# A change to a kernel

A Trainium2 kernel in raw Bass. Each change is traced through the code before it is run; then its result is given, and at the end why.

## The inputs

The reference program's inputs, by name, type and shape:

~~~text
L0_attn_x: float32 [16, 256, 128]
L0_attn_W_attn: float32 [128, 384]
L0_attn_b_attn: float32 [384]
L0_attn_W_proj: float32 [128, 128]
L0_attn_b_proj: float32 [128]
L0_attn_bias_table: float32 [32, 16]
L0_ffn_base_w: float32 [128, 128]
L0_ffn_base_b: float32 [128]
L0_ffn_lora_A: float32 [128, 8]
L0_ffn_lora_B: float32 [8, 8, 128]
L0_ffn_router_w: float32 [8, 128]
L0_ffn_router_b: float32 [8]
L1_attn_Wq: float32 [512, 128]
L1_attn_Wk: float32 [512, 128]
L1_attn_Wv: float32 [1024, 128]
L1_attn_Wg: float32 [1024, 128]
L1_attn_Wo: float32 [128, 1024]
L1_attn_gn_weight: float32 [1024]
L1_attn_gn_bias: float32 [1024]
L1_ffn_router_w: float32 [16, 128]
L1_ffn_bias: float32 [16]
L1_ffn_gate_w: float32 [16, 128, 128]
L1_ffn_up_w: float32 [16, 128, 128]
L1_ffn_down_w: float32 [16, 128, 128]
L1_ffn_sh_gate_w: float32 [128, 256]
L1_ffn_sh_up_w: float32 [128, 256]
L1_ffn_sh_down_w: float32 [256, 128]
~~~

## The kernel

This version passes the check below. Parts that the changes do not touch are left out, as marked.

~~~python
from contextlib import ExitStack
import concourse.bass as bass
from concourse import mybir
P = 128
F32 = mybir.dt.float32
F32R = mybir.dt.float32r
BF16 = mybir.dt.bfloat16
ALU = mybir.AluOpType
ACT = mybir.ActivationFunctionType
AX = mybir.AxisListType
BATCHES, T, C = 16, 256, 128
TILES = BATCHES * T // P
# ... lines 13 to 15 left out
GROUPS = TILES // GROUP
GT = GROUP * P
# ... lines 18 to 60 left out
def ffn_lora_phase(nc, tag, banks, used, x_res, ident, neg_half, w, background, x_first=None, x_rest=None, split=None):
    U = 4
    with ExitStack() as ctx:
        def sb(name, shape, dt=F32):
            return ctx.enter_context(nc.sbuf_tensor(f"{tag}_{name}", shape, dt))
        bank = bank_taker(banks)
        def sem(name):
            return new_sem(nc, used, f"{tag}_{name}")
# ... lines 69 to 95 left out
        def count(it, u, back=0):
            return it * U + (u + 1 - back)
        def wait_free(engine, semaphore, value):
            if not isinstance(value, int) or value > 0:
                engine.wait_ge(semaphore, value)
# ... lines 101 to 108 left out
        def _(dve):
            for p in range(2):
                dve.memset(om[:, p, :, LORA_ROWS:], 1.0).then_inc(ones_ready, 1)
            def layernorm(it, u):
# ... lines 113 to 124 left out
            def normalise(it, u):
# ... lines 126 to 159 left out
            def residual(it, u):
# ... lines 161 to 163 left out
            software_pipeline(dve, GROUPS // U, U, [
                (3, normalise), (2, router_shift), (4, layernorm), (2, gates), (0, residual)])
# ... lines 166 to 207 left out
        def _(act):
            def copy_xT(it, u):
# ... lines 210 to 212 left out
            def exponent(it, u):
# ... lines 214 to 219 left out
            software_pipeline(act, GROUPS // U, U, [
                (2, exponent), (3, copy_xT), (1, copy_omT)] + beside(act, 0))
# ... lines 222 to 244 left out
        self.last = [self.first[s] + (1 if b < BASE else 0) for s, b in enumerate(blocks)]
# ... lines 246 to 339 left out
def moe_route(nc, tag, banks, used, x_res, ident, neg_half, w, slots, places, background):
    I32 = mybir.dt.int32
    with ExitStack() as ctx:
        def sb(name, shape, dt=F32):
            return ctx.enter_context(nc.sbuf_tensor(f"{tag}_{name}", shape, dt))
        bank = bank_taker(banks)
        def sem(name):
            return new_sem(nc, used, f"{tag}_{name}")
# ... lines 348 to 354 left out
        x_hi = sb("x_hi", [P, GROUPS, GT], F32R)
# ... lines 356 to 403 left out
        def wait_free(engine, semaphore, value):
            if value > 0:
                engine.wait_ge(semaphore, value)
# ... lines 407 to 412 left out
        def _(dve):
            dve.memset(masked[:, :, MOE_E:], PAD).then_inc(pads_set, 1)
            dve.memset(wanted[:, :, MOE_K:], PAD).then_inc(pads_set, 1)
            def layernorm(g):
# ... lines 417 to 428 left out
            def split_x(g):
                dve.wait_ge(x_hi_ready, g + 1)
                dve.tensor_tensor(x_lo[:, g, :], ps_t[:, g % 2, :], x_hi[:, g, :].bitcast(F32), ALU.subtract).then_inc(x_split, 1)
            def topk_ops(s):
# ... lines 433 to 446 left out
                return [
                    lambda: dve.tensor_scalar(exp_l[:, :, :], exp_l[:, :, :], 1.0, None, ALU.add),
                    lambda: dve.reciprocal(score[:, :, :], exp_l[:, :, :]),
                    lambda: dve.tensor_tensor(biased[:, :, :], score[:, :, :], w["bias"][:, :].unsqueeze(1).to_broadcast([P, SEG, MOE_E]), ALU.add),
# ... lines 451 to 530 left out
            layernorm(0)
            for g in range(GROUPS):
                if g + 1 < GROUPS:
                    layernorm(g + 1)
# ... lines 535 to 578 left out
        def _(act):
            def normalise(g):
                act.wait_ge(shift_done, g + 1)
                for j in range(g * GROUP, (g + 1) * GROUP):
                    last = act.activation(rows[:, j, 0:C], x_res[:, j, :], ACT.Identity, bias=shift[:, j:j + 1], scale=rstd[:, j:j + 1])
                last.then_inc(xn_ready, 1)
            def copy_x_hi(g):
                act.wait_ge(xn_transposed, g + 1)
                act.copy(x_hi[:, g, :], ps_t[:, g % 2, :]).then_inc(x_hi_ready, 1)
# ... lines 588 to 591 left out
            def sigmoid(s):
                act.wait_ge(logits_transposed, (s + 1) * SEG // GROUP)
                wait_free(act, topk_step, (s - 1) * 24 + 2)
                act.activation(exp_l[:, :, :], ps_logit(s), ACT.Exp, scale=-1.0).then_inc(score_ready, 1)
# ... lines 596 to 608 left out
            normalise(0)
            for g in range(GROUPS):
                if g + 1 < GROUPS:
                    normalise(g + 1)
# ... lines 613 to 623 left out
        def _(pe):
# ... lines 625 to 630 left out
            def router(g):
# ... lines 632 to 635 left out
                pe.matmul(out, r_hi, x_hi[:, g, :], start=True, stop=False)
                pe.matmul(out, r_hi, x_lo[:, g, :], start=False, stop=False)
                pe.matmul(out, r_lo, x_hi[:, g, :], start=False, stop=True).then_inc(routed, 1)
# ... lines 639 to 658 left out
            def gate_up(t):
                hi, lo = (part[:, t // GROUP, t % GROUP * P:(t % GROUP + 1) * P] for part in (x_hi, x_lo))
                w_hi, w_lo = (part[:, :] for part in w["shared_up"])
# ... lines 662 to 664 left out
                pe.matmul(out, hi, w_lo, start=False, stop=False)
# ... lines 666 to 706 left out
def moe_blocks(nc, tag, banks, used, ident, w, slots, y_rows, places, order, back_first, split):
    I32 = mybir.dt.int32
    RB, RX, RY = 8, 3, 3
    ORDER, UNIT_OF, FIRST_UNIT, LAST_UNIT = order.blocks, order.unit_of, order.first, order.last
    UNITS, SEQ = len(UNIT_OF), len(ORDER)
    with ExitStack() as ctx:
        def sb(name, shape, dt=F32):
            return ctx.enter_context(nc.sbuf_tensor(f"{tag}_{name}", shape, dt))
        bank = bank_taker(banks)
        def sem(name):
            return new_sem(nc, used, f"{tag}_{name}")
        taken = sb("taken", [P, RB, ROW])
        x_hi = sb("block_x_hi", [P, RX, P], F32R)
# ... lines 720 to 734 left out
        def wait_free(engine, semaphore, value):
            if value > 0:
                engine.wait_ge(semaphore, value)
# ... lines 738 to 747 left out
        def _(dve):
            def split_x(s):
                dve.wait_ge(x_hi_ready, s + 1)
                dve.tensor_tensor(x_lo[:, s % RX, :], ps_x, x_hi[:, s % RX, :].bitcast(F32), ALU.subtract).then_inc(x_split, 1)
# ... lines 752 to 810 left out
        def _(act):
            def copy_x_hi(s):
# ... lines 813 to 815 left out
                act.copy(x_hi[:, s % RX, :], ps_x).then_inc(x_hi_ready, 1)
# ... lines 817 to 841 left out
        def _(pe):
# ... lines 843 to 846 left out
            def gate_up(k, at):
                s, i = UNIT_OF[k][0], k % 2
                hi, lo = x_hi[:, s % RX, :], x_lo[:, s % RX, :]
                if k == FIRST_UNIT[s]:
                    pe.wait_ge(x_split, s + 1)
                for out, (w_hi, w_lo), free, ready in ((ps_h[:, i, :], w["gate"], gated_ready, h_ready), (ps_u[:, i, :], w["up"], act_ready, u_ready)):
                    wait_free(pe, free, k - 1)
                    pe.matmul(out, hi, w_hi[:, bass.ds(at, HALF)], start=True, stop=False)
                    pe.matmul(out, hi, w_lo[:, bass.ds(at, HALF)], start=False, stop=False)
# ... lines 856 to 890 left out
FRONT_SEGMENTS = ((0, 10), (10, 12), (22, 10))
FRONT_MOST = max(n for _, n in FRONT_SEGMENTS)
class RouteFront:
    RANK_AT, ROW_AT, OPS = 27, 27, 32
    def __init__(self, nc, ctx, used, tag, x_res, ident, neg_half, w, slots):
        def sb(name, shape, dt=F32):
            return ctx.enter_context(nc.sbuf_tensor(f"{tag}_{name}", shape, dt))
        def sem(name):
            return new_sem(nc, used, f"{tag}_{name}")
# ... lines 900 to 906 left out
        self.x_hi = sb("x_hi", [P, T], F32R)
# ... lines 908 to 971 left out
    def normalise(self, pool, q):
# ... lines 973 to 983 left out
    def copy_hi(self, act, q, ps):
# ... lines 985 to 987 left out
        act.copy(self.x_hi[:, :], ps[:, 0:T]).then_inc(self.x_hi_ready, 1)
    def split(self, dve, q, ps):
        dve.wait_ge(self.x_hi_ready, q + 1)
        dve.tensor_tensor(self.x_lo[:, :], ps[:, 0:T], self.x_hi[:, :].bitcast(F32), ALU.subtract).then_inc(self.x_split, 1)
    def router(self, pe, q, ps):
        r_hi, r_lo = self.w["router"]
        pe.wait_ge(self.x_split, q + 1)
        for j in range(BATCH_TILES):
            hi, lo = self.x_hi[:, j * P:(j + 1) * P], self.x_lo[:, j * P:(j + 1) * P]
# ... lines 997 to 1008 left out
    def sigmoid(self, act, s):
# ... lines 1010 to 1013 left out
        act.activation(self.exp_l[:, 0:n, :], self.logits[:, s % 2, 0:n, :], ACT.Exp, scale=-1.0).then_inc(self.score_ready, 1)
    def choice_ops(self, dve, s, ps):
# ... lines 1016 to 1041 left out
        return [
            lambda: dve.tensor_scalar(exp_l, exp_l, 1.0, None, ALU.add),
            lambda: dve.reciprocal(score, exp_l),
            lambda: dve.tensor_tensor(biased, score, w["bias"][:, :].unsqueeze(1).to_broadcast([P, n, MOE_E]), ALU.add),
# ... lines 1046 to 1051 left out
            lambda: dve.tensor_tensor(by_group(tied), by_group(tied), w["before"][:, :].unsqueeze(1).to_broadcast([P, n, MOE_G * MOE_G]), ALU.mult),
# ... lines 1053 to 1098 left out
        before, ones = self.w["rank"][:, 0:P], self.w["rank"][:, P:]
# ... lines 1100 to 1119 left out
def moe_tail_phase(nc, tag, banks, used, x_res, ident, w, front, slots, out_rows, stored):
    order = SPREAD_ORDER
    I32 = mybir.dt.int32
    RB, RX, RY = 8, 3, 3
    ORDER, UNIT_OF, FIRST_UNIT, LAST_UNIT = order.blocks, order.unit_of, order.first, order.last
    UNITS, SEQ = len(UNIT_OF), len(ORDER)
    LAST = len(FRONT_SEGMENTS) - 1
    RANK_TILE = 13
    with ExitStack() as ctx:
        def sb(name, shape, dt=F32):
            return ctx.enter_context(nc.sbuf_tensor(f"{tag}_{name}", shape, dt))
        def sem(name):
            return new_sem(nc, used, f"{tag}_{name}")
        places = Places(nc, ctx, used, tag, w)
        x_hi = sb("x_hi", [P, 2, GT], F32R)
# ... lines 1135 to 1161 left out
        def wait_free(engine, semaphore, value):
            if value > 0:
                engine.wait_ge(semaphore, value)
# ... lines 1165 to 1179 left out
        def _(dve):
            def split_x(g):
                dve.wait_ge(x_hi_ready, g + 1)
                dve.tensor_tensor(x_lo[:, g % 2, :], ps_t, x_hi[:, g % 2, :].bitcast(F32), ALU.subtract).then_inc(x_split, 1)
# ... lines 1184 to 1191 left out
            def count_tokens(counts):
                dve.wait_ge(front.chain, (LAST + 1) * front.OPS)
# ... lines 1194 to 1197 left out
            for t in range(TILES):
# ... lines 1199 to 1206 left out
                if 4 <= t < RANK_TILE:
                    front.choose(dve, LAST, (t - 4) * 4, min((t - 3) * 4, front.ROW_AT))
                elif t == RANK_TILE:
                    front.choose(dve, LAST, front.ROW_AT, front.OPS, ps_rank)
# ... lines 1211 to 1256 left out
        def _(pool):
            front.inverse_std(pool, BATCHES - 1)
            front.normalise(pool, BATCHES - 1)
            for t in range(FRONT_BEHIND, FRONT_SEGMENTS[LAST][0]):
                front.scatter(pool, t)
            front.await_rows(pool, LAST)
            for t in range(FRONT_SEGMENTS[LAST][0], TILES):
# ... lines 1264 to 1282 left out
        def _(act):
            def copy_x_hi(g):
                act.wait_ge(xn_transposed, g + 1)
                wait_free(act, hu_ready, (g - 1) * GROUP)
                act.copy(x_hi[:, g % 2, :], ps_t).then_inc(x_hi_ready, 1)
# ... lines 1288 to 1296 left out
            for t in range(TILES):
# ... lines 1298 to 1303 left out
                if t == 3:
                    front.copy_logits(act, BATCHES - 1, ps_front)
                    front.sigmoid(act, LAST)
# ... lines 1307 to 1340 left out
        def _(pe):
# ... lines 1342 to 1347 left out
            def gate_up(t):
                g, at = t // GROUP, slice(t % GROUP * P, (t % GROUP + 1) * P)
                hi, lo = x_hi[:, g % 2, at], x_lo[:, g % 2, at]
                w_hi, w_lo = (part[:, :] for part in w["shared_up"])
# ... lines 1352 to 1355 left out
                pe.matmul(out, hi, w_lo, start=False, stop=False)
# ... lines 1357 to 1373 left out
            for t in range(TILES):
# ... lines 1375 to 1385 left out
                if t == RANK_TILE:
                    front.rank(pe, LAST, ps_rank)
# ... lines 1388 to 1400 left out
            def gate_up_block(k, at):
# ... lines 1402 to 1405 left out
                for out, (w_hi, w_lo), free, ready in ((ps_h[:, i, :], w["gate"], block_gated_ready, block_h_ready), (ps_u[:, i, :], w["up"], block_act_ready, block_u_ready)):
                    wait_free(pe, free, k - 1)
                    pe.matmul(out, hi, w_hi[:, bass.ds(at, HALF)], start=True, stop=False)
                    pe.matmul(out, hi, w_lo[:, bass.ds(at, HALF)], start=False, stop=False)
                    pe.matmul(out, lo, w_hi[:, bass.ds(at, HALF)], start=False, stop=True).then_inc(ready, 1)
            def transpose_block_act(k):
                i = k % 2
                pe.wait_ge(block_act_ready, k + 1)
                wait_free(pe, actT_by_act if i == 0 else actT_by_dve, k // 2)
                if k == 0:
                    pe.wait_ge(shared_added, GROUPS)
                for e in range(MOE_EPG):
                    last = pe.transpose(ps_a[:, i, e * P:(e + 1) * P], block_act[:, i, e * P:(e + 1) * P], ident[:, :])
                last.then_inc(block_act_transposed, 1)
            def down_block(k, at):
                s, i = UNIT_OF[k][0], k % 2
                first, final = k == FIRST_UNIT[s], k == LAST_UNIT[s]
                pe.wait_ge(actT_by_act if i == 0 else actT_by_dve, k // 2 + 1)
                if first:
                    wait_free(pe, y_copied, s)
                for e in range(MOE_EPG):
                    last = pe.matmul(ps_y, block_actT[:, i, e * P:(e + 1) * P], w["down"][:, bass.ds(at + e * C, C)],
                                     start=(first and e == 0), stop=(final and e == MOE_EPG - 1))
                last.then_inc(block_down_done, 1)
            columns = {}
            pe.wait_ge(places.placed, places.OPS)
            transpose_block(0)
            for k in range(UNITS + 2):
                if k < UNITS:
                    s, part = UNIT_OF[k]
                    b = ORDER[s]
                    if b < BASE:
                        columns[k] = pe.value_load(places.groups[0:1, part, b:b + 1], min_val=0, max_val=(MOE_G - 1) * HALF)
                    else:
                        columns[k] = NEW_GROUP[b - BASE] * HALF
                    gate_up_block(k, columns[k])
                    if k + 2 in FIRST_UNIT:
                        transpose_block(FIRST_UNIT.index(k + 2))
                if 1 <= k < UNITS + 1:
                    transpose_block_act(k - 1)
                if k >= 2:
                    down_block(k - 2, columns.pop(k - 2))
HEADS = 16
HEAD_D = C // HEADS
HEAD_GROUPS = HEADS // 4
WIDTH = 3 * P
NUM_BUCKETS, MAX_DISTANCE = 32, 128
MASKED = -1.0e30
def attention_phase(nc, tag, banks, used, x_res, ident, neg_half, w, background):
    GU = 2
    U = GU * HEAD_GROUPS
    Z, PR = 8, 8
    SCALE = HEAD_D ** -0.5
    with ExitStack() as ctx:
        def sb(name, shape, dt=F32):
            return ctx.enter_context(nc.sbuf_tensor(f"{tag}_{name}", shape, dt))
        bank = bank_taker(banks)
        def sem(name):
            return new_sem(nc, used, f"{tag}_{name}")
        stats = sb("stats", [P, GU, BATCH_TILES, 6])
        mv = sb("mv", [P, GU, BATCH_TILES, 2])
        var_eps = sb("var_eps", [P, GU, BATCH_TILES])
        rstd = sb("rstd", [P, GU, BATCH_TILES])
        xn = sb("xn", [P, BATCH_TILES, C])
        xnT = sb("xnT", [P, GU, T])
        x_hi, x_lo = sb("x_hi", [P, GU, T], F32R), sb("x_lo", [P, GU, T], F32R)
        v_aug = sb("v_aug", [P, GU, BATCH_TILES, HEADS, 32])
        qk = sb("qk", [P, 2, 2, T])
        z = sb("z", [P, Z, WIDTH])
        top = sb("top", [P, Z, BATCH_TILES])
        prob = sb("prob", [P, PR, WIDTH])
        avT = sb("avT", [P, 2, T])
        inv = sb("inv", [P, 2, BATCH_TILES, 4])
        y = sb("y", [P, BATCH_TILES, C])
        yT = sb("yT", [P, T])
        ps_s, ps_p = bank([P, 4, 512]), bank([P, 2, 512])
        ps_job, ps_attend = bank([P, 2, T]), bank([P, 2, T])
        ps_x = ps_v = ps_yT = ps_out = ps_job[:, 0, :]
        ps_av = ps_attend[:, 0, :]
        ps_heads = ps_attend[:, 1, :].rearrange("p (j i d) -> p j i d", j=BATCH_TILES, d=32)
        stats_done, aggr_done, eps_added, rstd_done, xn_ready = (sem(n) for n in ("stats_done", "aggr_done", "eps_added", "rstd_done", "xn_ready"))
        xn_transposed, xnT_ready, v_projected, v_ready = (sem(n) for n in ("xn_transposed", "xnT_ready", "v_projected", "v_ready"))
        qk_projected, qk_copied = sem("qk_projected"), sem("qk_copied")
        scores_ready, biased_done, shifted0, shifted1 = (sem(n) for n in ("scores_ready", "biased_done", "shifted0", "shifted1"))
        z_transposed, prob_ready, av_done, avT_ready, inv_done, y_ready = (sem(n) for n in ("z_transposed", "prob_ready", "av_done", "avT_ready", "inv_done", "y_ready"))
        heads_transposed = sem("heads_transposed")
        x_hi_ready, x_split, x_biased = sem("x_hi_ready"), sem("x_split"), sem("x_biased")
        y_transposed, yT_ready, out_ready, x_updated = (sem(n) for n in ("y_transposed", "yT_ready", "out_ready", "x_updated"))
        block = ctx.enter_context(nc.Block(no_gpsimd_drain=True))
        QUADS = BATCHES * HEAD_GROUPS
        def quad(it, k, back=0):
            return it * U + (k + 1 - back)
        def head(it, k, i, back=0):
            return (it * U + k) * 4 + (i + 1 - back)
        def seq(it, k, back=0):
            return it * GU + (k // HEAD_GROUPS + 1 - back)
        def wait_free(engine, semaphore, value):
            if not isinstance(value, int) or value > 0:
                engine.wait_ge(semaphore, value)
        def wait_ahead(engine, semaphore, value, most):
            wait_free(engine, semaphore, min(value, most) if isinstance(value, int) else value)
        def per_seq(at, emit):
            def stage(it, k):
                if k % HEAD_GROUPS == at:
                    emit(it, k)
            return stage
        def of_head(i, emit):
            return lambda it, k: emit(it, k, i)
        def x_seq(it, k):
            return x_res[:, bass.ds((it * GU + k // HEAD_GROUPS) * BATCH_TILES, BATCH_TILES), :]
        def slot(k, i):
            return k % 2 * 4 + i
        LAST = HEAD_GROUPS - 1
        @block.sync
        def _(sync):
            background(sync)
        @block.vector
        def _(dve):
            dve.memset(v_aug[:, :, :, :, HEAD_D:HEAD_D + 1], 1.0)
            dve.memset(v_aug[:, :, :, :, HEAD_D + 1:], 0.0)
            def layernorm(it, k):
                p = k // HEAD_GROUPS % GU
                xs = x_seq(it, k)
                for j in range(BATCH_TILES):
                    last = dve.bn_stats(stats[:, p, j, :], xs[:, j, :])
                last.then_inc(stats_done, 1)
                dve.wait_ge(stats_done, seq(it, k))
                dve.nop(nofuse=True)
                for j in range(BATCH_TILES):
                    last = dve.bn_aggr(mv[:, p, j, :], stats[:, p, j, :])
                last.then_inc(aggr_done, 1)
            def normalise(it, k):
                p = k // HEAD_GROUPS % GU
                xs = x_seq(it, k)
                dve.wait_ge(rstd_done, seq(it, k))
                wait_free(dve, xn_transposed, seq(it, k, 1))
                for j in range(BATCH_TILES):
                    last = dve.tensor_scalar(xn[:, j, :], xs[:, j, :], mv[:, p, j, 0:1], rstd[:, p, j:j + 1],
                                             ALU.subtract, ALU.mult)
                last.then_inc(xn_ready, 1)
            def add_v_bias(it, k):
                p = k // HEAD_GROUPS % GU
                dve.wait_ge(v_projected, seq(it, k))
                wait_free(dve, av_done, (it * GU + k // HEAD_GROUPS - 1) * HEAD_GROUPS)
                for j in range(BATCH_TILES):
                    last = dve.tensor_tensor(v_aug[:, p, j, :, 0:HEAD_D],
                                             ps_v[:, j * C:(j + 1) * C].rearrange("p (h d) -> p h d", d=HEAD_D),
                                             w["v_bias"][:, :].rearrange("p (h d) -> p h d", d=HEAD_D), ALU.add)
                last.then_inc(v_ready, 1)
            def bias_and_max(it, k, i):
                h, s = k % HEAD_GROUPS * 4 + i, slot(k, i)
                dve.wait_ge(scores_ready, quad(it, k))
                wait_free(dve, z_transposed, head(it, k, i, Z))
                dve.nop(nofuse=True)
                for j, cols in enumerate((slice(0, P), slice(P, WIDTH))):
                    bias = w["rel_bias"][:, h, P:T] if j == 0 else w["rel_bias"][:, h, :]
                    last = dve.tensor_tensor_reduce(out=z[:, s, cols], in0=ps_s[:, i, cols], in1=bias,
                                                    scale=1.0, scalar=-3.0e38, op0=ALU.add, op1=ALU.max,
                                                    accum_out=top[:, s, j:j + 1])
                last.then_inc(biased_done, 1)
            def divide(it, k):
                r, hg = k % 2, k % HEAD_GROUPS
                dve.wait_ge(heads_transposed, quad(it, k))
                dve.reciprocal(inv[:, r], ps_heads[:, :, :, HEAD_D]).then_inc(inv_done, 1)
                dve.wait_ge(inv_done, quad(it, k))
                if hg == 0:
                    wait_free(dve, y_transposed, seq(it, k, 1))
                dve.tensor_tensor(y[:, :, 4 * hg * HEAD_D:4 * (hg + 1) * HEAD_D].rearrange("p j (i d) -> p j i d", d=HEAD_D),
                                  ps_heads[:, :, :, 0:HEAD_D],
                                  inv[:, r].unsqueeze(3).to_broadcast([P, BATCH_TILES, 4, HEAD_D]), ALU.mult).then_inc(y_ready, 1)
            def residual(it, k):
                dve.wait_ge(out_ready, seq(it, k))
                dve.wait_ge(x_biased, seq(it, k))
                xs = x_seq(it, k).rearrange("p j c -> p (j c)")
                dve.tensor_tensor(xs, ps_out, xs, ALU.add).then_inc(x_updated, 1)
            software_pipeline(dve, BATCHES // GU, U, [
                (2, divide), (0, per_seq(LAST, residual)), (10, per_seq(0, layernorm)), (7, per_seq(0, add_v_bias)),
                (5, of_head(0, bias_and_max)), (9, per_seq(0, normalise)), (5, of_head(1, bias_and_max)),
                (5, of_head(2, bias_and_max)), (5, of_head(3, bias_and_max))])
        @block.gpsimd
        def _(pool):
            def inverse_std(it, k):
                p = k // HEAD_GROUPS % GU
                pool.wait_ge(aggr_done, seq(it, k))
                pool.nop(nofuse=True)
                pool.tensor_scalar(var_eps[:, p, :], mv[:, p, :, 1], LN_EPS, None, ALU.add).then_inc(eps_added, 1)
                pool.wait_ge(eps_added, seq(it, k))
                pool.tensor_tensor(rstd[:, p, :], var_eps[:, p, :], neg_half[:, 0:BATCH_TILES], ALU.pow).then_inc(rstd_done, 1)
            def split_x(it, k):
                p = k // HEAD_GROUPS % GU
                xs = x_seq(it, k)
                pool.wait_ge(x_hi_ready, seq(it, k))
                wait_free(pool, qk_projected, (it * GU + k // HEAD_GROUPS - 1) * HEAD_GROUPS)
                pool.tensor_tensor(x_lo[:, p, :], xnT[:, p, :], x_hi[:, p, :].bitcast(F32), ALU.subtract).then_inc(x_split, 1)
                pool.wait_ge(xn_ready, seq(it, k))
                pool.tensor_tensor(xs, xs, w["proj_bias"][:, :].unsqueeze(1).to_broadcast([P, BATCH_TILES, C]), ALU.add).then_inc(x_biased, 1)
            def shift(it, k, i):
                s = slot(k, i)
                pool.wait_ge(biased_done, head(it, k, i))
                if i % 2 == 1:
                    pool.tensor_tensor(z[:, s, 0:P], top[:, s, 0:1].to_broadcast([P, P]), z[:, s, 0:P], ALU.subtract)
                pool.tensor_tensor(z[:, s, P:WIDTH], top[:, s, 1:2].to_broadcast([P, WIDTH - P]),
                                   z[:, s, P:WIDTH], ALU.subtract).then_inc(shifted1, 1)
            software_pipeline(pool, BATCHES // GU, U, [
                (4, of_head(2, shift)), (4, of_head(3, shift)), (8, per_seq(0, split_x)), (5, of_head(0, shift)),
                (5, of_head(1, shift)), (10, per_seq(0, inverse_std))])
        @block.scalar
        def _(act):
            def copy_xT(it, k):
                p = k // HEAD_GROUPS % GU
                act.wait_ge(xn_transposed, seq(it, k))
                act.copy(xnT[:, p, :], ps_x).then_inc(xnT_ready, 1)
                wait_free(act, qk_projected, (it * GU + k // HEAD_GROUPS - 1) * HEAD_GROUPS)
                act.copy(x_hi[:, p, :], ps_x).then_inc(x_hi_ready, 1)
            def copy_qk(it, k):
                r, hg = k % 2, k % HEAD_GROUPS
                act.wait_ge(qk_projected, quad(it, k))
                wait_free(act, scores_ready, quad(it, k, 2))
                act.activation(qk[:, r, 0, :], ps_job[:, 0, :], ACT.Identity, bias=w["q_bias"][:, hg:hg + 1], scale=SCALE)
                act.activation(qk[:, r, 1, :], ps_job[:, 1, :], ACT.Identity, bias=w["k_bias"][:, hg:hg + 1]).then_inc(qk_copied, 1)
            def shift_tile0(it, k, i):
                s = slot(k, i)
                act.wait_ge(biased_done, head(it, k, i))
                act.activation(z[:, s, 0:P], z[:, s, 0:P], ACT.Identity, bias=top[:, s, 0:1], scale=-1.0).then_inc(shifted0, 1)
            def exponent(it, k, i):
                act.wait_ge(z_transposed, head(it, k, i))
                wait_free(act, av_done, quad(it, k, 2))
                act.activation(prob[:, slot(k, i), :], ps_p[:, i % 2, 0:WIDTH], ACT.Exp, scale=-1.0).then_inc(prob_ready, 1)
            def copy_avT(it, k):
                act.wait_ge(av_done, quad(it, k))
                wait_free(act, heads_transposed, quad(it, k, 2))
                act.copy(avT[:, k % 2, :], ps_av).then_inc(avT_ready, 1)
            def copy_yT(it, k):
                act.wait_ge(y_transposed, seq(it, k))
                wait_free(act, out_ready, seq(it, k, 1))
                act.copy(yT[:, :], ps_yT).then_inc(yT_ready, 1)
            software_pipeline(act, BATCHES // GU, U, [
                (3, of_head(3, exponent)), (8, per_seq(0, copy_xT)), (1, per_seq(LAST, copy_yT)), (4, of_head(2, shift_tile0)),
                (3, copy_avT), (4, of_head(0, exponent)), (4, of_head(1, exponent)), (6, copy_qk), (4, of_head(2, exponent)),
                (5, of_head(0, shift_tile0))])
        @block.tensor
        def _(pe):
            def transpose_x(it, k):
                pe.wait_ge(xn_ready, seq(it, k))
                wait_free(pe, qk_copied, (it * GU + k // HEAD_GROUPS) * HEAD_GROUPS - 2)
                for j in range(BATCH_TILES):
                    last = pe.transpose(ps_x[:, j * P:(j + 1) * P], xn[:, j, :], ident[:, :])
                last.then_inc(xn_transposed, 1)
            def project_v(it, k):
                p = k // HEAD_GROUPS % GU
                pe.wait_ge(x_hi_ready, seq(it, k))
                wait_free(pe, qk_copied, (it * GU + k // HEAD_GROUPS) * HEAD_GROUPS - 1)
                for j in range(BATCH_TILES):
                    last = pe.matmul(ps_v[:, j * C:(j + 1) * C], xnT[:, p, j * P:(j + 1) * P], w["v_w"][:, :], start=True, stop=True)
                last.then_inc(v_projected, 1)
            def project_qk(it, k):
                p, hg = k // HEAD_GROUPS % GU, k % HEAD_GROUPS
                wait_free(pe, qk_copied, quad(it, k, 1))
                if hg == 0:
                    pe.wait_ge(x_split, seq(it, k))
                    pe.wait_ge(v_ready, seq(it, k))
                    wait_free(pe, yT_ready, seq(it, k, 2))
                elif hg == 1:
                    wait_free(pe, x_updated, seq(it, k, 2))
                elif hg == 2:
                    wait_ahead(pe, x_hi_ready, seq(it, k, -1), BATCHES)
                else:
                    wait_ahead(pe, v_ready, seq(it, k, -1), BATCHES)
                for i in range(2):
                    w_hi, w_lo = w["qk_hi"][:, i, hg, :], w["qk_lo"][:, i, hg, :]
                    pe.matmul(ps_job[:, i, :], w_hi, x_hi[:, p, :], start=True, stop=False)
                    pe.matmul(ps_job[:, i, :], w_hi, x_lo[:, p, :], start=False, stop=False)
                    last = pe.matmul(ps_job[:, i, :], w_lo, x_hi[:, p, :], start=False, stop=True)
                last.then_inc(qk_projected, 1)
            def scores(it, k):
                rows = [slice(32 * i, 32 * i + 32) for i in range(4)]
                q, kk = qk[:, k % 2, 0, :], qk[:, k % 2, 1, :]
                pe.wait_ge(qk_copied, quad(it, k))
                wait_free(pe, biased_done, head(it, k, 3, 4))
                for i, at in enumerate(rows):
                    pe.matmul(ps_s[:, i, 0:P], q[at, 0:P], kk[at, 0:P], start=True, stop=True)
                for i, at in enumerate(rows):
                    last = pe.matmul(ps_s[:, i, P:WIDTH], q[at, P:T], kk[at, :], start=True, stop=True)
                last.then_inc(scores_ready, 1)
            def transpose_z(it, k, i):
                s = slot(k, i)
                if i % 2 == 0:
                    pe.wait_ge(shifted0, (it * U + k) * 2 + (i // 2 + 1))
                pe.wait_ge(shifted1, head(it, k, i))
                wait_free(pe, prob_ready, head(it, k, i, 2))
                for j in range(3):
                    last = pe.transpose(ps_p[:, i % 2, j * P:(j + 1) * P], z[:, s, j * P:(j + 1) * P], ident[:, :])
                last.then_inc(z_transposed, 1)
            def attend(it, k):
                p, hg = k // HEAD_GROUPS % GU, k % HEAD_GROUPS
                pe.wait_ge(prob_ready, head(it, k, 3))
                if hg == 0:
                    pe.wait_ge(v_ready, seq(it, k))
                wait_free(pe, y_ready, quad(it, k, 1))
                for i in range(4):
                    pr, rows = prob[:, slot(k, i), :], slice(32 * i, 32 * i + 32)
                    pe.matmul(ps_av[rows, :], v_aug[:, p, 0, 4 * hg + i, :], pr[:, 0:T], start=True, stop=False, skip_group_check=True)
                for i in range(4):
                    pr, rows = prob[:, slot(k, i), :], slice(32 * i, 32 * i + 32)
                    last = pe.matmul(ps_av[rows, P:T], v_aug[:, p, 1, 4 * hg + i, :], pr[:, T:], start=False, stop=True, skip_group_check=True)
                last.then_inc(av_done, 1)
            def transpose_heads(it, k):
                pe.wait_ge(avT_ready, quad(it, k))
                for j in range(BATCH_TILES):
                    last = pe.transpose(ps_heads[:, j].rearrange("p i d -> p (i d)"), avT[:, k % 2, j * P:(j + 1) * P], ident[:, :])
                last.then_inc(heads_transposed, 1)
            def transpose_y(it, k):
                pe.wait_ge(y_ready, quad(it, k))
                wait_ahead(pe, qk_copied, quad(it, k, -4), QUADS)
                wait_free(pe, x_updated, seq(it, k, 1))
                for j in range(BATCH_TILES):
                    last = pe.transpose(ps_yT[:, j * P:(j + 1) * P], y[:, j, :], ident[:, :])
                last.then_inc(y_transposed, 1)
            def project_out(it, k):
                pe.wait_ge(yT_ready, seq(it, k))
                wait_ahead(pe, qk_copied, quad(it, k, -5), QUADS)
                for j in range(BATCH_TILES):
                    last = pe.matmul(ps_out[:, j * C:(j + 1) * C], yT[:, j * P:(j + 1) * P], w["proj_w"][:, :], start=True, stop=True)
                last.then_inc(out_ready, 1)
            software_pipeline(pe, BATCHES // GU, U, [
                (5, scores), (3, attend), (4, of_head(0, transpose_z)), (4, of_head(1, transpose_z)), (6, project_qk),
                (4, of_head(2, transpose_z)), (4, of_head(3, transpose_z)), (3, transpose_heads),
                (1, per_seq(LAST, project_out)), (2, per_seq(LAST, transpose_y)), (9, per_seq(0, transpose_x)), (8, per_seq(0, project_v))])
def bucket_one_hot():
    import math
    import numpy as np
    dist = T - 1 - np.arange(2 * T)
    rp = np.maximum(dist, 0)
    exact = NUM_BUCKETS // 2
    large = exact + (np.log(np.maximum(rp, 1).astype(np.float32) / np.float32(exact)) / np.float32(math.log(MAX_DISTANCE / exact))
                     * np.float32(NUM_BUCKETS - exact)).astype(np.int32)
    bucket = np.where(rp < exact, rp, np.minimum(large, NUM_BUCKETS - 1))
    hot = (np.arange(NUM_BUCKETS)[:, None] == bucket[None]) & (dist >= 0)
    return np.concatenate([hot.astype(np.float32), np.where(dist < 0, MASKED, 0.0).astype(np.float32)[None]])
def attention_weights(nc, ctx):
    def sb(name, shape, dt=F32):
        return ctx.enter_context(nc.sbuf_tensor(name, shape, dt))
    qk_shape = [P, 2, HEAD_GROUPS, P]
    w = dict(qk_w=sb("qk_w", qk_shape), qk_hi=sb("qk_w_hi", qk_shape, F32R), qk_lo=sb("qk_w_lo", qk_shape, F32R), v_w=sb("v_w", [P, C]), proj_w=sb("proj_w", [P, C]),
             qk_bias=sb("qk_bias", [P, 2, HEAD_GROUPS]), v_bias=sb("v_bias", [P, C]),
             proj_bias=sb("proj_bias", [P, C]), rel_bias=sb("rel_bias", [P, HEADS, T]),
             table=sb("bias_table", [NUM_BUCKETS + 1, HEADS]), hot=sb("bias_hot", [NUM_BUCKETS + 1, 2 * T]), flip=sb("bias_flip", [P, P]),
             by_distance=sb("bias_by_distance", [HEADS, 2 * T]), reversed_rows=sb("bias_reversed", [P, HEADS, T]))
    w["q_bias"], w["k_bias"] = w["qk_bias"][:, 0, :], w["qk_bias"][:, 1, :]
    return w
ATTENTION_LOADS = ("qk_w", "v_w", "proj_w", "qk_bias", "v_bias", "proj_bias", "flip")
def flat(tensor):
    if len(tensor.shape) == 4:
        return tensor[:, :, :, :].rearrange("p a b c -> p (a b c)")
    if len(tensor.shape) == 3:
        return tensor[:, :, :].rearrange("p a b -> p (a b)")
    return tensor[:, :]
def flip_bias(nc, banks, used, w, weights_loaded, spread):
    hi_done = new_sem(nc, used, "bias_hi_done")
    ps = bank_taker(banks)([P, 8, 512])
    flipped, done, done_v = (new_sem(nc, used, f"bias_{n}") for n in ("flipped", "done", "done_v"))
    chunks = HEADS * T // 512
    rows, out = flat(w["reversed_rows"]), flat(w["rel_bias"])
    with nc.Block(no_gpsimd_drain=True) as block:
        @block.scalar
        def _(act):
            act.wait_ge(weights_loaded, len(ATTENTION_LOADS) * 16)
            act.mul(w["q_bias"], w["q_bias"], HEAD_D ** -0.5)
            act.copy(flat(w["qk_hi"]), flat(w["qk_w"])).then_inc(hi_done, 1)
            for n in range(0, chunks, 2):
                act.wait_ge(flipped, n + 1)
                act.copy(out[:, n * 512:(n + 1) * 512], ps[:, n, :]).then_inc(done, 1)
        @block.vector
        def _(dve):
            for n in range(1, chunks, 2):
                dve.wait_ge(flipped, n + 1)
                dve.tensor_copy(out[:, n * 512:(n + 1) * 512], ps[:, n, :]).then_inc(done_v, 1)
        @block.gpsimd
        def _(pool):
            pool.wait_ge(hi_done, 1)
            pool.tensor_tensor(flat(w["qk_lo"]), flat(w["qk_w"]), flat(w["qk_hi"]).bitcast(F32), ALU.subtract)
        @block.tensor
        def _(pe):
            pe.wait_ge(weights_loaded, len(ATTENTION_LOADS) * 16)
            pe.wait_ge(spread, 16)
            for n in range(chunks):
                pe.matmul(ps[:, n, :], w["flip"][:, :], rows[:, n * 512:(n + 1) * 512], start=True, stop=True).then_inc(flipped, 1)
RET_H, RET_D, RET_V = 8, 64, 128
RET_COLUMNS = 2 * RET_H * RET_D + 2 * RET_H * RET_V
RET_PAIRS = RET_H // 2
def retention_phase(nc, tag, banks, used, x_res, ident, neg_half, w, y_rows, back, back_ready, front):
    GU = 2
    U = GU * RET_PAIRS
    GATES = 4
    STEPS = BATCHES * RET_PAIRS
    RANKS = {40: 0, 60: 1}
    SIGMOIDS = {25: 0, 49: 1}
    CHOICES = {0: (26, 40), 1: (50, 60)}
    SCATTERS = {step: (step - 42,) for step in range(42, 52)} | {62: (10, 11), 63: (12, 13)}
    with ExitStack() as ctx:
        def sb(name, shape, dt=F32):
            return ctx.enter_context(nc.sbuf_tensor(f"{tag}_{name}", shape, dt))
        bank = bank_taker(banks)
        def sem(name):
            return new_sem(nc, used, f"{tag}_{name}")
# ... lines 1811 to 1815 left out
        x_hi, x_lo = sb("x_hi", [P, 2, T], F32R), sb("x_lo", [P, 2, T], F32R)
# ... lines 1817 to 1836 left out
        qk_projected, plain_ready, turned_ready, rotated_ready = (sem(n) for n in ("qk_projected", "plain_ready", "turned_ready", "rotated_ready"))
# ... lines 1838 to 1844 left out
        def pair(it, k, back=0):
            return it * U + (k + 1 - back)
        def seq(it, k, back=0):
            return it * GU + (k // RET_PAIRS + 1 - back)
        def wait_free(engine, semaphore, value):
            if not isinstance(value, int) or value > 0:
                engine.wait_ge(semaphore, value)
        def wait_ahead(engine, semaphore, value, most):
            engine.wait_ge(semaphore, min(value, most) if isinstance(value, int) else value)
        def per_seq(at, emit):
            def stage(it, k):
                if k % RET_PAIRS == at:
                    emit(it, k)
            return stage
        def x_seq(it, k):
            return x_res[:, bass.ds((it * GU + k // RET_PAIRS) * BATCH_TILES, BATCH_TILES), :]
        def swaps(it, k, back=0):
# ... lines 1862 to 1864 left out
        def _(sync):
# ... lines 1866 to 1874 left out
            def load_back(it, k):
                q, r = it * GU + k // RET_PAIRS, k // RET_PAIRS % 2
# ... lines 1877 to 1881 left out
            every_step(-12, STEPS, U, [(5, swap_halves), (12, per_seq(0, load_back))])
        @block.vector
        def _(dve):
# ... lines 1885 to 1889 left out
            def layernorm(it, k):
# ... lines 1891 to 1911 left out
            def split_x(it, k):
                p = k // RET_PAIRS % 2
                dve.wait_ge(x_hi_ready, seq(it, k))
                dve.tensor_tensor(x_lo[:, p, :], ps_x, x_hi[:, p, :].bitcast(F32), ALU.subtract).then_inc(x_split, 1)
# ... lines 1916 to 1944 left out
            def residual(it, k):
# ... lines 1946 to 1977 left out
            every_step(-9, STEPS, U, [
                (1, shift_of_head), (0, front_statistics), (3, decay), (0, front_choice(0)), (0, front_aggregate), (6, per_seq(0, split_x)),
                (0, front_split), (0, front_rows), (4, turn), (0, front_choice(1)), (2, head_statistics), (0, front_choice(2)),
                (7, per_seq(0, normalise_x)), (1, gate_heads), (0, front_choice(3)),
                (0, per_seq(RET_PAIRS - 1, residual)), (8, per_seq(0, layernorm)), (9, per_seq(0, add_back))])
        @block.gpsimd
        def _(pool):
# ... lines 1985 to 2006 left out
            def front_normalise(it, k):
                at = it * U + k
                if at % 4 == 1 and at >= 5:
                    front.normalise(pool, at // 4 - 1)
# ... lines 2011 to 2019 left out
            every_step(-8, STEPS, U, [
                (4, rotate), (2, inverse_head_std), (8, per_seq(0, inverse_std)), (0, front_std), (0, front_normalise), (0, front_scatter)])
        @block.scalar
        def _(act):
            def copy_x_hi(it, k):
                act.wait_ge(xn_transposed, seq(it, k))
                wait_free(act, gate_projected, (it * GU + k // RET_PAIRS - 1) * RET_PAIRS)
                act.copy(x_hi[:, k // RET_PAIRS % 2, :], ps_x).then_inc(x_hi_ready, 1)
            def copy_plain(it, k):
                act.wait_ge(qk_projected, pair(it, k))
                wait_free(act, rotated_ready, pair(it, k, 2))
                act.copy(twins[:, k % 2, 0].rearrange("p i t -> p (i t)"), ps_a[:, :]).then_inc(plain_ready, 1)
            def copy_value(it, k):
# ... lines 2033 to 2035 left out
                wait_free(act, heads_ready, (it * GU + k // RET_PAIRS - 1) * RET_PAIRS)
# ... lines 2037 to 2041 left out
            def normalise_heads(it, k):
# ... lines 2043 to 2045 left out
                for i in range(4):
                    last = act.activation(normed[:, r, i, :], ps_o[:, r, i * RET_V:(i + 1) * RET_V], ACT.Identity,
                                          bias=head_shift[:, r, i:i + 1], scale=head_rstd[:, r, i:i + 1])
                last.then_inc(normed_ready, 1)
            def scale_heads(it, k):
# ... lines 2051 to 2053 left out
                for i in range(2):
                    last = act.activation(affine[:, k % 2, i, :], ps_z[:, i * T:(i + 1) * T], ACT.Identity,
                                          bias=w["gn_bias"][:, h + i:h + i + 1], scale=w["gn_weight"][:, h + i:h + i + 1])
# ... lines 2057 to 2066 left out
            every_step(-6, STEPS, U, [
                (6, per_seq(0, copy_x_hi)), (0, front_copy), (1, normalise_heads), (5, copy_plain), (5, copy_value), (1, scale_heads), (3, silu_gate),
                (0, front_sigmoid)])
        @block.tensor
        def _(pe):
# ... lines 2072 to 2084 left out
            def project_qk(it, k):
# ... lines 2086 to 2091 left out
                for i in range(2):
                    last = three_pass(ps_a[:, i * T:(i + 1) * T], weights(i * RET_H * RET_D + n * P, P), (x_hi[:, p, :], x_lo[:, p, :]))
                last.then_inc(qk_projected, 1)
            def project_v(it, k):
# ... lines 2096 to 2108 left out
                three_pass(ps_b[:, :], (x_hi[:, p, at], x_lo[:, p, at]), weights(2 * RET_H * RET_D + half * 512, 512)).then_inc(v_projected, 1)
            def project_gate(it, k):
# ... lines 2111 to 2114 left out
                for i in range(2):
                    column = 2 * RET_H * RET_D + RET_H * RET_V + (2 * n + i) * RET_V
                    last = three_pass(ps_a[:, i * T:(i + 1) * T], weights(column, RET_V), (x_hi[:, p, :], x_lo[:, p, :]))
                last.then_inc(gate_projected, 1)
            def scores(it, k):
# ... lines 2120 to 2128 left out
            def retain(it, k):
                p, n = k // RET_PAIRS % 2, k % RET_PAIRS
                pe.wait_ge(decayed_ready, pair(it, k))
                if n % 2 == 0:
                    pe.wait_ge(value_ready, (it * GU + k // RET_PAIRS) * RET_PAIRS + n + 2)
# ... lines 2134 to 2146 left out
            def project_out(it, k):
# ... lines 2148 to 2173 left out
            every_step(-6, STEPS, U, [
                (0, front_job), (6, per_seq(0, transpose_x)), (3, scores), (5, project_qk), (2, retain), (5, project_v), (1, transpose_heads),
                (3, project_gate), (0, project_out)])
# ... lines 2177 to 2217 left out
def build(nc, d, out):
    with ExitStack() as ctx:
        def sb(name, shape, dt=F32):
            return ctx.enter_context(nc.sbuf_tensor(name, shape, dt))
        def sem(name):
            return ctx.enter_context(nc.semaphore(name))
        banks = ctx.enter_context(nc.psum_tensor("banks", [P, 8, 512], F32))
# ... lines 2225 to 2234 left out
        before = sb("before", [P, MOE_G * MOE_G])
# ... lines 2236 to 2251 left out
        moe = dict(gate=gate, up=up, shared_up=shared_up, down=moe_down[:, 0:MOE_ROUTED], shared_down=moe_down[:, MOE_ROUTED:],
                   router=(router_hi[:, :], router_lo[:, :]), bias=moe_bias, before=before, rank=moe_rank, **tables)
# ... lines 2254 to 2330 left out
        with ExitStack() as ret_ctx:
            ret = retention_weights(nc, ret_ctx)
            back = ret_ctx.enter_context(nc.sbuf_tensor("back_of_seq", [P, 2, BATCH_TILES, C], F32))
# ... lines 2334 to 2350 left out
def kernel(**inputs):
# ... lines 2352 to 2373 left out
    def stacked(a):
        a = a.reshape(-1, HEADS, HEAD_D)
        return np.pad(a, ((0, 0), (0, 0), (0, 32 - HEAD_D))).reshape(a.shape[0], HEAD_GROUPS * P)
    host["qk_w"] = np.concatenate([stacked(wa[:, 0:C]), stacked(wa[:, C:2 * C])], axis=1)
    host["v_w"] = wa[:, 2 * C:]
    host["qk_bias"] = np.concatenate([stacked(ba[None, i * C:(i + 1) * C]).reshape(HEAD_GROUPS, P).T for i in range(2)], axis=1)
# ... lines 2380 to 2398 left out
~~~

## The check

Each version is built for the chip and then run in the instruction-level simulator with its race detector on. The run must end, and the outputs must be finite and agree with the reference within bounds. A version can fail by a data race, a semaphore race, a deadlock, NaN or inf, wrong values, a read of memory that it has not written, or a refusal by the build. The simulator fills memory that was never written with NaN and refuses most reads of bytes that still belong to an earlier tile.

## Change 1, to the kernel above

~~~diff
--- before.py
+++ after.py
@@ -1485,7 +1485,7 @@
         ps_heads = ps_attend[:, 1, :].rearrange("p (j i d) -> p j i d", j=BATCH_TILES, d=32)
         stats_done, aggr_done, eps_added, rstd_done, xn_ready = (sem(n) for n in ("stats_done", "aggr_done", "eps_added", "rstd_done", "xn_ready"))
         xn_transposed, xnT_ready, v_projected, v_ready = (sem(n) for n in ("xn_transposed", "xnT_ready", "v_projected", "v_ready"))
-        qk_projected, qk_copied = sem("qk_projected"), sem("qk_copied")
+        q_projected, k_projected, q_copied, k_copied = (sem(n) for n in ("q_projected", "k_projected", "q_copied", "k_copied"))
         scores_ready, biased_done, shifted0, shifted1 = (sem(n) for n in ("scores_ready", "biased_done", "shifted0", "shifted1"))
         z_transposed, prob_ready, av_done, avT_ready, inv_done, y_ready = (sem(n) for n in ("z_transposed", "prob_ready", "av_done", "avT_ready", "inv_done", "y_ready"))
         heads_transposed = sem("heads_transposed")
@@ -1595,7 +1595,7 @@
                 p = k // HEAD_GROUPS % GU
                 xs = x_seq(it, k)
                 pool.wait_ge(x_hi_ready, seq(it, k))
-                wait_free(pool, qk_projected, (it * GU + k // HEAD_GROUPS - 1) * HEAD_GROUPS)
+                wait_free(pool, k_projected, (it * GU + k // HEAD_GROUPS - 1) * HEAD_GROUPS)
                 pool.tensor_tensor(x_lo[:, p, :], xnT[:, p, :], x_hi[:, p, :].bitcast(F32), ALU.subtract).then_inc(x_split, 1)
                 pool.wait_ge(xn_ready, seq(it, k))
                 pool.tensor_tensor(xs, xs, w["proj_bias"][:, :].unsqueeze(1).to_broadcast([P, BATCH_TILES, C]), ALU.add).then_inc(x_biased, 1)
@@ -1615,14 +1615,15 @@
                 p = k // HEAD_GROUPS % GU
                 act.wait_ge(xn_transposed, seq(it, k))
                 act.copy(xnT[:, p, :], ps_x).then_inc(xnT_ready, 1)
-                wait_free(act, qk_projected, (it * GU + k // HEAD_GROUPS - 1) * HEAD_GROUPS)
+                wait_free(act, k_projected, (it * GU + k // HEAD_GROUPS - 1) * HEAD_GROUPS)
                 act.copy(x_hi[:, p, :], ps_x).then_inc(x_hi_ready, 1)
             def copy_qk(it, k):
                 r, hg = k % 2, k % HEAD_GROUPS
-                act.wait_ge(qk_projected, quad(it, k))
+                act.wait_ge(q_projected, quad(it, k))
                 wait_free(act, scores_ready, quad(it, k, 2))
-                act.activation(qk[:, r, 0, :], ps_job[:, 0, :], ACT.Identity, bias=w["q_bias"][:, hg:hg + 1], scale=SCALE)
-                act.activation(qk[:, r, 1, :], ps_job[:, 1, :], ACT.Identity, bias=w["k_bias"][:, hg:hg + 1]).then_inc(qk_copied, 1)
+                act.activation(qk[:, r, 0, :], ps_job[:, 0, :], ACT.Identity, bias=w["q_bias"][:, hg:hg + 1], scale=SCALE).then_inc(q_copied, 1)
+                act.wait_ge(k_projected, quad(it, k))
+                act.activation(qk[:, r, 1, :], ps_job[:, 1, :], ACT.Identity, bias=w["k_bias"][:, hg:hg + 1]).then_inc(k_copied, 1)
             def shift_tile0(it, k, i):
                 s = slot(k, i)
                 act.wait_ge(biased_done, head(it, k, i))
@@ -1647,20 +1648,20 @@
         def _(pe):
             def transpose_x(it, k):
                 pe.wait_ge(xn_ready, seq(it, k))
-                wait_free(pe, qk_copied, (it * GU + k // HEAD_GROUPS) * HEAD_GROUPS - 2)
+                wait_free(pe, q_copied, (it * GU + k // HEAD_GROUPS) * HEAD_GROUPS - 2)
                 for j in range(BATCH_TILES):
                     last = pe.transpose(ps_x[:, j * P:(j + 1) * P], xn[:, j, :], ident[:, :])
                 last.then_inc(xn_transposed, 1)
             def project_v(it, k):
                 p = k // HEAD_GROUPS % GU
                 pe.wait_ge(x_hi_ready, seq(it, k))
-                wait_free(pe, qk_copied, (it * GU + k // HEAD_GROUPS) * HEAD_GROUPS - 1)
+                wait_free(pe, q_copied, (it * GU + k // HEAD_GROUPS) * HEAD_GROUPS - 1)
                 for j in range(BATCH_TILES):
                     last = pe.matmul(ps_v[:, j * C:(j + 1) * C], xnT[:, p, j * P:(j + 1) * P], w["v_w"][:, :], start=True, stop=True)
                 last.then_inc(v_projected, 1)
             def project_qk(it, k):
                 p, hg = k // HEAD_GROUPS % GU, k % HEAD_GROUPS
-                wait_free(pe, qk_copied, quad(it, k, 1))
+                wait_free(pe, k_copied, quad(it, k, 1))
                 if hg == 0:
                     pe.wait_ge(x_split, seq(it, k))
                     pe.wait_ge(v_ready, seq(it, k))
@@ -1675,12 +1676,12 @@
                     w_hi, w_lo = w["qk_hi"][:, i, hg, :], w["qk_lo"][:, i, hg, :]
                     pe.matmul(ps_job[:, i, :], w_hi, x_hi[:, p, :], start=True, stop=False)
                     pe.matmul(ps_job[:, i, :], w_hi, x_lo[:, p, :], start=False, stop=False)
-                    last = pe.matmul(ps_job[:, i, :], w_lo, x_hi[:, p, :], start=False, stop=True)
-                last.then_inc(qk_projected, 1)
+                    pe.matmul(ps_job[:, i, :], w_lo, x_hi[:, p, :], start=False, stop=True).then_inc(k_projected if i else q_projected, 1)
             def scores(it, k):
                 rows = [slice(32 * i, 32 * i + 32) for i in range(4)]
                 q, kk = qk[:, k % 2, 0, :], qk[:, k % 2, 1, :]
-                pe.wait_ge(qk_copied, quad(it, k))
+                pe.wait_ge(q_copied, quad(it, k))
+                pe.wait_ge(k_copied, quad(it, k))
                 wait_free(pe, biased_done, head(it, k, 3, 4))
                 for i, at in enumerate(rows):
                     pe.matmul(ps_s[:, i, 0:P], q[at, 0:P], kk[at, 0:P], start=True, stop=True)
@@ -1716,14 +1717,14 @@
                 last.then_inc(heads_transposed, 1)
             def transpose_y(it, k):
                 pe.wait_ge(y_ready, quad(it, k))
-                wait_ahead(pe, qk_copied, quad(it, k, -4), QUADS)
+                wait_ahead(pe, q_copied, quad(it, k, -4), QUADS)
                 wait_free(pe, x_updated, seq(it, k, 1))
                 for j in range(BATCH_TILES):
                     last = pe.transpose(ps_yT[:, j * P:(j + 1) * P], y[:, j, :], ident[:, :])
                 last.then_inc(y_transposed, 1)
             def project_out(it, k):
                 pe.wait_ge(yT_ready, seq(it, k))
-                wait_ahead(pe, qk_copied, quad(it, k, -5), QUADS)
+                wait_ahead(pe, q_copied, quad(it, k, -5), QUADS)
                 for j in range(BATCH_TILES):
                     last = pe.matmul(ps_out[:, j * C:(j + 1) * C], yT[:, j * P:(j + 1) * P], w["proj_w"][:, :], start=True, stop=True)
                 last.then_inc(out_ready, 1)
~~~

### Trace

1. The diff, hunk by hunk.
 - Semaphores: `qk_projected` and `qk_copied` become `q_projected`, `k_projected`, `q_copied` and `k_copied`.
 - GpSimd `split_x`: the guard on `x_lo` now waits on `k_projected`.
 - ScalarE `copy_xT`: the guard on `x_hi` now waits on `k_projected`. `copy_qk`: the copy of `ps_job[:, 0, :]` waits on `q_projected` and increments `q_copied`; the copy of `ps_job[:, 1, :]` waits on `k_projected` and increments `k_copied`.
 - TensorE `transpose_x` and `project_v`: waits move to `q_copied`. `project_qk`: the entry wait moves to `k_copied`, and each half's third matmul increments its own semaphore.
 - `scores` waits on both copy semaphores.
 - `transpose_y` and `project_out`: `wait_ahead` moves to `q_copied`.
 No buffer, shape or index changes.

2. New names and counts. All four semaphores come from `sem(...)` before the block. Each gets one increment per quad from one engine: `k_projected if i else q_projected` gives `q_projected` at i=0 and `k_projected` at i=1, while the two activations give one increment each. After quad index n (from 0) each stands at n+1, ending at 64 = `QUADS`. `quad(it, k)` is it*8 + k + 1, so first trip 1, middle trip (it=4, k=0) 33, last (it=7, k=7) 64. The waits match these values. No printed line of this phase still uses a removed name. The phase uses two more semaphores; the total in use is not printed, and the growth is small against 256.

3. Can the split deadlock? `project_qk` has no wait between i=0 and i=1, so once its entry waits pass it issues all six matmuls. `copy_qk` waits for q, copies, waits for k, copies. The k increment does not depend on `q_copied`, so no cycle appears here. The next `project_qk` needs `k_copied` at n, which ScalarE reaches after both halves. This point closes on `last`-free straight-line code in the i loop.

4. Guards on `x_hi` and `x_lo`. `copy_xT` and `split_x` wait for `k_projected` of (sequence - 1)*4, e.g. 4 at sequence 2, since the buffers have two slots. The last reader of the old slot is the third matmul at i=1, which carries `k_projected`. The Trainium skill states that matmuls start and complete in program order, so the q matmuls are also finished. Bytes are safe.

5. The `qk` SBUF buffer. `copy_qk` writes `qk[:, r, 0, :]` and `qk[:, r, 1, :]` after `scores_ready` at `quad(it, k, 2)`, the previous user of slot r. `scores` waits for both new semaphores before reading. That covers both producers explicitly.

6. Which PSUM bank holds the two halves? `ps_job` is `bank([P, 2, T])` with T=256 and fp32: 2 * 256 * 4 = 2048 bytes per partition, exactly one bank. The phase takes `[P, 4, 512]` (4 banks), `[P, 2, 512]` (2), `[P, 2, T]` (1) and `[P, 2, T]` (1), a total of 8, all of `banks` `[P, 8, 512]`. `bank_taker`'s body is left out, but the sizes leave no room for the two halves to sit in separate banks: 4+2+2+2 would be 10. So q and k share one bank, on all 128 partitions.

7. What now overlaps in `project_qk` against `copy_qk`, first trip (quad 0)? TensorE issues three matmuls into `ps_job[:, 0, :]`; the third raises `q_projected` to 1. TensorE goes straight on to three matmuls of 256 columns into `ps_job[:, 1, :]`. ScalarE, at `act.wait_ge(q_projected, 1)`, is released and reads `ps_job[:, 0, :]`. Its wait on `k_projected` stands after that read. Nothing orders this read with the i=1 writes.
 In the old code the only increment followed the last i=1 matmul, so ScalarE could not enter the bank until TensorE was done. The middle trip (33) and last (64) repeat the overlap.
 Are disjoint columns enough? The Trainium skill's PSUM page says that TensorE writing and ScalarE reading one bank × quadrant at once raises a `PSUM_COLLISION`, at disjoint columns too, and that the hardware does not arbitrate. Here the quadrants coincide, so this is a bank conflict.

8. Do the `has_written` bits add a value fault? The `start=True` at i=1 clears bits over the whole bank, but the i=0 group has already finished its third matmul, and cleared bits leave data alone. No sum is lost.

9. The relaxed waits on the jobs. `software_pipeline` is left out, so exact steps are not claimed, but the wait values tell enough. `transpose_x` for sequence 1 waits for `q_copied` at 1*4 - 2 = 2, i.e. the q copy of quad 1. It then writes `ps_x = ps_job[:, 0, :]`. The bytes of q are already copied, but ScalarE's copy of `ps_job[:, 1, :]` for quad 1 signals only `k_copied`, and this wait does not cover it. If TensorE comes here directly after projecting quad 1, its write meets that ScalarE read in the same bank. `project_v` (3 for sequence 1), `transpose_y` and `project_out` have the same weakened wait. The later `project_qk` wait on `k_copied` comes too late to cover these. This is a second family of the same conflict.

10. Neighbours. `project_qk`'s entry `wait_free(pe, k_copied, quad(it, k, 1))` still covers the previous quad's reads, both of them: ScalarE is a strict FIFO and the q copy precedes the k copy. `ps_attend`, `ps_s` and `ps_p` waits are untouched.

11. Weighing. Counts, deadlock, operands and bytes come out sound. The fault is the first `project_qk`/`copy_qk` pair: ScalarE reads one half of a single 2 KiB bank while TensorE may still write the other half, with no ordering wait. It recurs on every quad and is met before the relaxed job waits of step 9. The forecast is a data race in the form of a PSUM bank conflict.

Verdict before the run: it fails with a data race (chance of passing: 5 in 100).

### Result

The version failed with a data race.

~~~text
PsumBankConflict: PSUM bank conflict (core 0): Activation READ(banks) and the earlier PE WRITE(banks) both use PSUM bank 6, partitions 0-31, and nothing orders them: the earlier instruction is PE instruction #179 and engine Activation is only synchronized with PE instructions through #176.
Prior Instruction I-2712 :  PE Matmult out=[dt.float32@banks_set+3328:[[4096, 128], [1, 256]]] in=[dt.float32r@attn_x_hi_set:[[512, 128], [1, 256]], dt.float32r@qk_w_lo_set+512:[[1024, 128], [1, 128]]] start_tensor_calc=False stop_tensor_calc=True tile_size=(128, 128) tile_position=(0, 0)  update:S[attn_k_projected]++1
Current Instruction I-2158 : ACT Activation wait:S[attn_q_projected]>=1 out=[dt.float32@attn_qk_set:[[1024, 128], [1, 256]]] in=[dt.float32@banks_set+3072:[[4096, 128], [1, 256]], dt.float32@qk_bias_set:[[8, 128], [1, 1]], 0.3535533905932738, 0] func=ActivationFunctionType.Identity  update:S[attn_q_copied]++1
~~~

## Why change 1 failed

Another version passed the same check. Against the failing version (the hunks that bear on the fault; 3 others are left out):

~~~diff
--- before.py
+++ after.py
@@ -1615,15 +1615,14 @@
                 p = k // HEAD_GROUPS % GU
                 act.wait_ge(xn_transposed, seq(it, k))
                 act.copy(xnT[:, p, :], ps_x).then_inc(xnT_ready, 1)
-                wait_free(act, k_projected, (it * GU + k // HEAD_GROUPS - 1) * HEAD_GROUPS)
+                wait_free(act, qk_projected, (it * GU + k // HEAD_GROUPS - 1) * HEAD_GROUPS)
                 act.copy(x_hi[:, p, :], ps_x).then_inc(x_hi_ready, 1)
             def copy_qk(it, k):
                 r, hg = k % 2, k % HEAD_GROUPS
-                act.wait_ge(q_projected, quad(it, k))
+                act.wait_ge(qk_projected, quad(it, k))
                 wait_free(act, scores_ready, quad(it, k, 2))
-                act.activation(qk[:, r, 0, :], ps_job[:, 0, :], ACT.Identity, bias=w["q_bias"][:, hg:hg + 1], scale=SCALE).then_inc(q_copied, 1)
-                act.wait_ge(k_projected, quad(it, k))
-                act.activation(qk[:, r, 1, :], ps_job[:, 1, :], ACT.Identity, bias=w["k_bias"][:, hg:hg + 1]).then_inc(k_copied, 1)
+                act.activation(qk[:, r, 0, :], ps_job[:, 0, :], ACT.Identity, bias=w["q_bias"][:, hg:hg + 1], scale=SCALE)
+                act.activation(qk[:, r, 1, :], ps_job[:, 1, :], ACT.Identity, bias=w["k_bias"][:, hg:hg + 1]).then_inc(qk_copied, 1)
             def shift_tile0(it, k, i):
                 s = slot(k, i)
                 act.wait_ge(biased_done, head(it, k, i))
@@ -1641,27 +1640,27 @@
                 wait_free(act, out_ready, seq(it, k, 1))
                 act.copy(yT[:, :], ps_yT).then_inc(yT_ready, 1)
             software_pipeline(act, BATCHES // GU, U, [
-                (3, of_head(3, exponent)), (8, per_seq(0, copy_xT)), (1, per_seq(LAST, copy_yT)), (4, of_head(2, shift_tile0)),
+                (3, of_head(3, exponent)), (4, of_head(2, shift_tile0)), (8, per_seq(0, copy_xT)), (1, per_seq(LAST, copy_yT)),
                 (3, copy_avT), (4, of_head(0, exponent)), (4, of_head(1, exponent)), (6, copy_qk), (4, of_head(2, exponent)),
                 (5, of_head(0, shift_tile0))])
         @block.tensor
         def _(pe):
             def transpose_x(it, k):
                 pe.wait_ge(xn_ready, seq(it, k))
-                wait_free(pe, q_copied, (it * GU + k // HEAD_GROUPS) * HEAD_GROUPS - 2)
+                wait_free(pe, qk_copied, (it * GU + k // HEAD_GROUPS) * HEAD_GROUPS - 2)
                 for j in range(BATCH_TILES):
                     last = pe.transpose(ps_x[:, j * P:(j + 1) * P], xn[:, j, :], ident[:, :])
                 last.then_inc(xn_transposed, 1)
             def project_v(it, k):
                 p = k // HEAD_GROUPS % GU
                 pe.wait_ge(x_hi_ready, seq(it, k))
-                wait_free(pe, q_copied, (it * GU + k // HEAD_GROUPS) * HEAD_GROUPS - 1)
+                wait_free(pe, qk_copied, (it * GU + k // HEAD_GROUPS) * HEAD_GROUPS - 1)
                 for j in range(BATCH_TILES):
                     last = pe.matmul(ps_v[:, j * C:(j + 1) * C], xnT[:, p, j * P:(j + 1) * P], w["v_w"][:, :], start=True, stop=True)
                 last.then_inc(v_projected, 1)
             def project_qk(it, k):
                 p, hg = k // HEAD_GROUPS % GU, k % HEAD_GROUPS
-                wait_free(pe, k_copied, quad(it, k, 1))
+                wait_free(pe, qk_copied, quad(it, k, 1))
                 if hg == 0:
                     pe.wait_ge(x_split, seq(it, k))
                     pe.wait_ge(v_ready, seq(it, k))
@@ -1676,12 +1675,12 @@
                     w_hi, w_lo = w["qk_hi"][:, i, hg, :], w["qk_lo"][:, i, hg, :]
                     pe.matmul(ps_job[:, i, :], w_hi, x_hi[:, p, :], start=True, stop=False)
                     pe.matmul(ps_job[:, i, :], w_hi, x_lo[:, p, :], start=False, stop=False)
-                    pe.matmul(ps_job[:, i, :], w_lo, x_hi[:, p, :], start=False, stop=True).then_inc(k_projected if i else q_projected, 1)
+                    last = pe.matmul(ps_job[:, i, :], w_lo, x_hi[:, p, :], start=False, stop=True)
+                last.then_inc(qk_projected, 1)
             def scores(it, k):
                 rows = [slice(32 * i, 32 * i + 32) for i in range(4)]
                 q, kk = qk[:, k % 2, 0, :], qk[:, k % 2, 1, :]
-                pe.wait_ge(q_copied, quad(it, k))
-                pe.wait_ge(k_copied, quad(it, k))
+                pe.wait_ge(qk_copied, quad(it, k))
                 wait_free(pe, biased_done, head(it, k, 3, 4))
                 for i, at in enumerate(rows):
                     pe.matmul(ps_s[:, i, 0:P], q[at, 0:P], kk[at, 0:P], start=True, stop=True)
@@ -1717,21 +1716,21 @@
                 last.then_inc(heads_transposed, 1)
             def transpose_y(it, k):
                 pe.wait_ge(y_ready, quad(it, k))
-                wait_ahead(pe, q_copied, quad(it, k, -4), QUADS)
+                wait_ahead(pe, qk_copied, quad(it, k, -4), QUADS)
                 wait_free(pe, x_updated, seq(it, k, 1))
                 for j in range(BATCH_TILES):
                     last = pe.transpose(ps_yT[:, j * P:(j + 1) * P], y[:, j, :], ident[:, :])
                 last.then_inc(y_transposed, 1)
             def project_out(it, k):
                 pe.wait_ge(yT_ready, seq(it, k))
-                wait_ahead(pe, q_copied, quad(it, k, -5), QUADS)
+                wait_ahead(pe, qk_copied, quad(it, k, -5), QUADS)
                 for j in range(BATCH_TILES):
                     last = pe.matmul(ps_out[:, j * C:(j + 1) * C], yT[:, j * P:(j + 1) * P], w["proj_w"][:, :], start=True, stop=True)
                 last.then_inc(out_ready, 1)
             software_pipeline(pe, BATCHES // GU, U, [
-                (5, scores), (3, attend), (4, of_head(0, transpose_z)), (4, of_head(1, transpose_z)), (6, project_qk),
-                (4, of_head(2, transpose_z)), (4, of_head(3, transpose_z)), (3, transpose_heads),
-                (1, per_seq(LAST, project_out)), (2, per_seq(LAST, transpose_y)), (9, per_seq(0, transpose_x)), (8, per_seq(0, project_v))])
+                (5, scores), (0, per_seq(LAST, project_out)), (1, per_seq(LAST, transpose_y)), (8, per_seq(0, transpose_x)), (7, per_seq(0, project_v)),
+                (3, attend), (4, of_head(0, transpose_z)), (4, of_head(1, transpose_z)), (6, project_qk),
+                (4, of_head(2, transpose_z)), (4, of_head(3, transpose_z)), (3, transpose_heads)])
 def bucket_one_hot():
     import math
     import numpy as np
~~~

`project_qk` now ends its first half with `.then_inc(k_projected if i else q_projected, 1)`, and TensorE goes straight on to the second half. `copy_qk` opens with `act.wait_ge(q_projected, quad(it, k))`, so ScalarE reads `ps_job[:, 0, :]` before its wait on `k_projected`.

The message fits quad 0: the read waits for `attn_q_projected` at 1. Its read starts at fp32 element 3072 = 6 * 512, and the write at 3328 = 3072 + 256. Both are in bank 6, each 256 columns wide and disjoint. ScalarE is ordered after PE only through #176, which is the q half's third matmul by the count of three per half; #179 is the k half's third.

The deciding rule, in the message and on the PSUM page, is that two engines may not use one bank and quadrant unordered, even at different columns.

The repair puts one `last.then_inc(qk_projected, 1)` after both halves and makes `copy_qk` wait for it before its first read. It also signals `qk_copied` only after the second copy. That orders the accesses, so it cures the fault. The passing version also reorders the pipelines, which this pair does not need.

A chip is exposed too: the PSUM page gives `PSUM_COLLISION`, status 1004 and wrong read data when such accesses overlap.

The trace in hindsight. The forecast was right. Step 7 decided it, resting on step 6's count of 4 + 2 + 1 + 1 = 8 banks, so that both halves share one. The body of `bank_taker` is left out, but offsets 3072 and 3328 in bank 6 confirm the count. 

Step 9's second conflict, at `transpose_x`, `project_v`, `transpose_y` and `project_out`, is likely but not run, since the check stopped at quad 0; it also rests on the left-out `software_pipeline`. The passing version does not have it, because its `qk_copied` follows both copies. Steps 3 and 5 are not tested by this result.

When one semaphore is split into one per half of a PSUM tile, add up the tile's bytes: if both halves lie in one 2 KiB bank and quadrant, the reader of the first half must still wait for the writer of the second, or that writer must wait for this read, and whoever writes the bank next after both halves must wait for both reads.
